# A change to a kernel

A Trainium2 kernel in raw Bass. Each change is traced through the code before it is run; then its result is given, and at the end why.

## The inputs

From the reference program:

~~~python
kernel_name = 'mk_adaln_ffn_d2_seqx_r8_7c649d'
~~~

The reference program's inputs, by name, type and shape:

~~~text
x: float32 [64, 32, 512]
cond_512: float32 [64, 64]
L0_cond_weights: float32 [4, 32, 32, 3]
L0_cond_biases: float32 [4, 32]
L0_cond_mod_w: float32 [4, 32, 64]
L0_cond_mod_b: float32 [4, 32]
L0_ffn_gate_w: float32 [16, 512]
L0_ffn_bias: float32 [16]
L0_ffn_Wg: float32 [16, 256, 512]
L0_ffn_Wu: float32 [16, 256, 512]
L0_ffn_Wd: float32 [16, 512, 256]
L0_ffn_Sg: float32 [256, 512]
L0_ffn_Su: float32 [256, 512]
L0_ffn_Sd: float32 [512, 256]
L1_cond_weights: float32 [4, 32, 32, 3]
L1_cond_biases: float32 [4, 32]
L1_cond_mod_w: float32 [4, 32, 64]
L1_cond_mod_b: float32 [4, 32]
L1_ffn_W_base: float32 [512, 512]
L1_ffn_b_base: float32 [512]
L1_ffn_W_gate: float32 [8, 512]
L1_ffn_A: float32 [8, 16, 512]
L1_ffn_B: float32 [8, 512, 16]
~~~

## The kernel

This version passes the check below. Parts that the changes do not touch are left out, as marked.

~~~python
import numpy as np
from contextlib import ExitStack
import concourse.bass as bass
import concourse.mybir as mybir
P = 128
B, C, L = 64, 32, 512
SPG = P // C
NG = B * C // P
STYLE, LAYERS, TAPS = 64, 4, 3
NTAP = 18
HC = L // P
E0, TOP0, I0 = 16, 4, 256
IC = I0 // P
E1, R1, TOP1 = 8, 16, 2
GU = 2 * I0
PACK = HC * (L + E1 + E1 * R1) + L
DOWN = HC * GU
NPACK = 1 + E0 + 1
TILES = NG * TOP0 + E0
CAP = NG * P
SPARE = E0 * CAP
ROWS = SPARE + E0 * P
PADDED = L + 2
CONV_SCALE = 1.0 / float(np.sqrt(C * TAPS ** 2))
EPS = 1e-8
BLUR = 0.125
C_ID, C_TRI, C_ONE = 0, P, 2 * P
C_E = 3 * P
C_T = C_E + E0
C_P = C_T + TILES
C_SP = C_P + 1
C_FIRST = C_SP + E0
C_END = C_FIRST + E0
def build(nc, a, out):
    F, R, I, U = mybir.dt.float32, mybir.dt.float32r, mybir.dt.int32, mybir.dt.uint32
    ALU, ACT, AX = mybir.AluOpType, mybir.ActivationFunctionType, mybir.AxisListType
    ADD, SUB, MUL = ALU.add, ALU.subtract, ALU.mult
    ds = bass.ds
    ctx = ExitStack()
    with ctx:
        top = [nc.sbuf_base]
        def at(name, shape, dt, offset=None):
            size = int(np.prod(shape[1:])) * 4
            if offset is None:
                offset = (top[0] + 31) // 32 * 32
                top[0] = offset + size
            return nc.alloc_sbuf_tensor_at(name, shape, dt, offset=offset), offset
        def new(name, shape, dt=F):
            return at(name, shape, dt)[0]
# ... lines 50 to 54 left out
        SLOT = 2 * PACK
        in34_end = top[0]
        pack, pack_at = at("pack", [P, 3, 2, PACK], R, (in34_end - SLOT * 4) // 32 * 32)
# ... lines 58 to 62 left out
        raws = [rawp[:, 0, :], raw1[:, :], rawp[:, 1, :]]
# ... lines 64 to 97 left out
        before = new("before", [P, E0])
# ... lines 99 to 111 left out
        bb = new("bb", [P, L])
# ... lines 113 to 127 left out
        hwT = at("hwT", [P, 2, 2, P], R, zT_at)[0]
        yo = at("yo", [P, 2, L], F, prow_at)[0]
# ... lines 130 to 134 left out
        bank = [ctx.enter_context(nc.psum_tensor(f"bank{k}", [P, 512], F)) for k in range(8)]
        xtok = nc.dram_tensor("token_x", (NG * P, L), F).ap()
        ytok = nc.dram_tensor("token_y", (NG * P, L), F).ap()
        xs = nc.dram_tensor("sorted_x", (ROWS, L), F).ap()
        ys = nc.dram_tensor("tile_y", (TILES * P, L), F).ap()
        x1d = nc.dram_tensor("x1_rows", (NG * P, L), F).ap()
        LAST = 4
        RANK = P
        HT = 2 * P
        def place(package):
            return (package + 2) % 3
        def hold(eng, semaphore, count):
            eng.wait_ge(semaphore, count)
            eng.nop(nofuse=True)
        def sem(name):
            return ctx.enter_context(nc.semaphore(name))
# ... lines 151 to 175 left out
        s_low = sem("low_rank_steps")
        s_saved = [sem(f"crow_saved{u}") for u in range(2)]
        s_hot = sem("one_hots")
        s_rank = sem("ranks")
        s_slots = sem("slots_ready")
        s_padi = sem("padding_rows")
        s_yslot = sem("result_rows")
        s_cnt = sem("counts_summed")
        s_route = sem("routing_ready")
        s_pool_in = [sem(f"scatter_rows_in{u}") for u in range(2)]
        s_idx = sem("index_columns")
        s_scat = [sem(f"scattered{u}") for u in range(2)]
        s_padded = sem("padding_scattered")
        s_zero = sem("zero_rows")
        s_raw = [sem(f"raw_pack_in{u}") for u in range(3)]
        s_pk_hi = [sem(f"pack_high{u}") for u in range(3)]
        s_pk = sem("pack_ready")
        s_tx = [sem(f"tile_in{u}") for u in range(2)]
        s_txt = sem("tile_xt")
        s_txh = sem("tile_xt_high")
        s_txl = sem("tile_xt_low")
        s_tup = sem("tile_up")
        s_tsg = sem("tile_silu")
        s_tz = sem("tile_z")
        s_tzt = sem("tile_zt")
        s_tzh = sem("tile_zt_high")
        s_tzl = sem("tile_zt_low")
        s_tdn = sem("tile_down")
        s_ty = sem("tile_y")
        s_tys = [sem(f"tile_saved{u}") for u in range(2)]
        s_gsh = [sem(f"shared_rows_in{u}") for u in range(2)]
# ... lines 207 to 213 left out
        s_ht = sem("low_rank_transposed")
        s_hth = sem("low_rank_high")
        s_htl = sem("low_rank_low")
        s_sum = sem("layer1_sums")
        s_fin = sem("out_rows")
        s_out = [sem(f"out_saved{u}") for u in range(2)]
        block = ctx.enter_context(nc.Block())
        NB = NG // 2
        BANKS = 12
        CREDIT = 2
        def body_loop(eng, body, first=0):
            with eng.Fori(first, NB - 1) as i:
                body(i, False)
            body(NB - 1, True)
        def nothing(k):
            pass
        def staggered(eng, body, late):
            body(0, False, nothing)
            with eng.Fori(1, NB - 1) as i:
                body(i, False, late(i - 1))
            body(NB - 1, True, late(NB - 2))
        @block.sync
        def _(sp):
# ... lines 237 to 243 left out
            sp.dma_start(gbias[:, :], a["gate_bias"]).then_inc(s_const, 16)
            sp.dma_start(bb[:, :], a["base_bias"]).then_inc(s_const, 16)
            for g in range(2):
                sp.dma_start(xrow[:, g, :], a["x"][g]).then_inc(s_x[0][g], 16)
            for u in range(2):
                sp.sem_inc(s_saved[u], 16)
            def chain0(i, last):
                if not last:
                    for u in range(2):
                        sp.wait_ge(s_val[0], BANKS * i + 1 + u)
                        sp.dma_start(xrow[:, u, :], a["x"][ds(2 * i + 2 + u, 1), :, :].rearrange("a p l -> p (a l)"))\
                          .then_inc(s_x[0][u], 16)
                for u in range(2):
                    sp.wait_ge(s_crow[0], 2 * i + u + 1)
                    sp.dma_start(xtok[ds((2 * i + u) * P, P), :], crow[:, u, :]).then_inc(s_saved[u], 16)
            with sp.Fori(0, NB - 1) as i:
                chain0(i, False)
            def load(h, u, src, row, free=True):
                if free:
                    sp.wait_ge(s_txt, 2 * h + u - 1)
                sp.dma_start(tin[:, u, :], src[ds(row, P), :]).then_inc(s_tx[u], 16)
            for u in range(2):
                sp.wait_ge(s_saved[u], 16 * NB)
                load(0, u, xtok, u * P, free=False)
            chain0(NB - 1, True)
            for u in range(2):
                sp.wait_ge(s_saved[u], 16 * (NB + 1))
            with sp.Fori(0, NG // 2 - 1) as i:
                for u in range(2):
                    load(i + 1, u, xtok, (2 * i + 2 + u) * P)
            sp.wait_ge(s_route, 1)
            for u in range(2):
                sp.wait_ge(s_scat[u], 16 * TOP0 * NB)
            sp.wait_ge(s_padded, 16 * E0)
            def block_of(t):
                return sp.value_load(tab[0:1, 1, ds(t, 1)], min_val=0, max_val=SPARE - P)
            for u in range(2):
                load(NG // 2, u, xs, block_of(u))
            with sp.Fori(0, TILES // 2 - 1) as i:
                for u in range(2):
                    load(NG // 2 + i + 1, u, xs, block_of(2 * i + 2 + u))
            sp.wait_ge(s_pk, NPACK)
            def load1(g, u):
                sp.dma_start(xrow[:, u, :], a["x"][ds(g, 1), :, :].rearrange("a p l -> p (a l)"))\
                  .then_inc(s_x[1][u], 16)
                sp.dma_start(gath[:, u, TOP0, :], ytok[ds(g * P, P), :]).then_inc(s_gsh[u], 16)
            def keep_x1(g, u):
                sp.wait_ge(s_comb, g + 1)
                sp.dma_start(x1d[ds(g * P, P), :], xrow[:, u, :]).then_inc(s_x1s[u], 16)
            for u in range(2):
                load1(u, u)
            for u in range(2):
                keep_x1(u, u)
            for u in range(2):
                sp.sem_inc(s_out[u], 16)
            def residual(i):
                for u in range(2):
                    hold(sp, s_x1s[u], 16 * i + 16)
                    sp.wait_ge(s_fin, 2 * i + u + 1)
                    sp.dma_start(res[:, u, :], x1d[ds((2 * i + u) * P, P), :]).then_inc(s_res[u], 16)
            def store_out(i):
                for u in range(2):
                    sp.wait_ge(s_fin, 2 * i + u + 1 + CREDIT)
                    sp.dma_start(out[ds((2 * i + u) * P, P), :], yo[:, u, :]).then_inc(s_out[u], 16)
            def next_in(i):
                for u in range(2):
                    hold(sp, s_x1s[u], 16 * i + 16)
                    sp.wait_ge(s_val[1], BANKS * i + 1 + u)
                    load1(2 * i + 2 + u, u)
                for u in range(2):
                    keep_x1(2 * i + 2 + u, u)
# ... lines 315 to 322 left out
            for u in range(2):
                sp.wait_ge(s_out[u], 16 * (NB + 1))
        def chain_scalar(act, c):
            def body(i, last, late):
                k = 0
                for layer, u, h in ([(0, 0, 0), (0, 1, 0)] + [(1, u, h) for u in range(2) for h in range(2)]
# ... lines 329 to 331 left out
                    b = bank[BANK_OF[layer][u][h]]
                    act.wait_ge(s_split[c], BANKS * i + k)
                    hold(act, s_conv[c], BANKS * i + k)
                    v = val[:, (k + 1) % 2, :]
# ... lines 336 to 345 left out
                if not last:
                    for u in range(2):
                        k += 1
                        act.wait_ge(s_split[c], BANKS * i + k)
                        act.wait_ge(s_x[c][u], 16 * i + 32)
                        if c == 1:
                            act.wait_ge(s_comb, 2 * i + 3 + u)
                        act.activation(val[:, (k + 1) % 2, :], xrow[:, u, :], ACT.Copy,
                                       scale=mod_s[:, c, 0, ds(2 * i + 2 + u, 1)]).then_inc(s_val[c], 1)
                for u in range(2):
                    if c == 0:
# ... lines 357 to 368 left out
        def chain_xt_high(act, c, i):
            for u in range(2):
                act.wait_ge(s_xt[c], 2 * i + u + 1)
                act.activation(xT[:, u, 0, :, :].rearrange("p c t -> p (c t)"), bank[6 + u][:, :], ACT.Copy)\
                   .then_inc(s_xth[c], 1)
        BANK_OF = {0: [[0], [1]], 1: [[2, 3], [4, 5]], 2: [[0, 1], [2, 3]], 3: [[4], [5]]}
        def split(dve, c, n, slot_, dst):
            dve.wait_ge(s_val[c], n)
            dve.tensor_copy(dst(0), val[:, slot_, :]).then_inc(s_hi[c], 1)
            dve.wait_ge(s_hi[c], n)
            dve.tensor_tensor(dst(1), val[:, slot_, :], dst(0).bitcast(F), SUB).then_inc(s_split[c], 1)
        def chain_xt_low(dve, c, i):
            for u in range(2):
                dve.wait_ge(s_xth[c], 2 * i + u + 1)
                dve.tensor_tensor(xT[:, u, 1, :, :].rearrange("p c t -> p (c t)"), bank[6 + u][:, :],
                                  xT[:, u, 0, :, :].rearrange("p c t -> p (c t)").bitcast(F), SUB)\
                   .then_inc(s_xtl[c], 1)
        def chain_vector(dve, c):
            def dst1(u):
                return lambda p: in1[:, u, p, 1:L + 1]
# ... lines 389 to 406 left out
        PARTS = ((0, 0), (0, 1), (1, 0))
        def products(pe, dst, terms, start=True, stop=True):
            n = len(terms) * len(PARTS)
            k = 0
            for lhs, rhs in terms:
                for p, q in PARTS:
                    mm = pe.matmul(dst, lhs(p), rhs(q), start=start and k == 0, stop=stop and k == n - 1)
                    k += 1
            return mm
        def chain_tensor(pe, c):
            def tap(n):
                return lambda p: taps[c][:, p, n, :]
            def body(i, last, late):
                for u in range(2):
                    pe.wait_ge(s_split[c], BANKS * i + 1 + u)
                    products(pe, bank[BANK_OF[0][u][0]][:, :],
                             [(tap(k), lambda p, u=u, k=k: in1[:, u, p, k:k + L]) for k in range(TAPS)])\
                        .then_inc(s_conv[c], 1)
                    late(1 + u)
                for u in range(2):
                    pe.wait_ge(s_split[c], BANKS * i + 3 + u)
                    for h in range(2):
                        products(pe, bank[BANK_OF[1][u][h]][:, :],
                                 [(tap(3 + 4 - 2 * k + h), lambda p, u=u, k=k: in2[:, u, p, k:k + L])
                                  for k in range(TAPS)]).then_inc(s_conv[c], 1)
                    late(4 + 2 * u)
                for u in range(2):
                    pe.wait_ge(s_split[c], BANKS * i + 6 + 2 * u)
                    for h, where in ((0, ((1, 0), (0, 1), (1, 1))), (1, ((0, 1), (1, 1), (0, 2)))):
                        products(pe, bank[BANK_OF[2][u][h]][:, :],
                                 [(tap(9 + k), lambda p, u=u, s=s, q=q: in3[:, u, s, p, q:q + L])
                                  for k, (s, q) in enumerate(where)]).then_inc(s_conv[c], 1)
                    late(8 + 2 * u)
                for u in range(2):
                    pe.wait_ge(s_split[c], BANKS * i + 10 + 2 * u)
                    products(pe, bank[BANK_OF[3][u][0]][:, :],
                             [(tap(12 + r), lambda p, u=u, r=r: in4[:, u, r % 2, p, r // 2:r // 2 + L])
                              for r in range(6)]).then_inc(s_conv[c], 1)
                    late(11 + u)
            return body
        def chain_turn(pe, c, i):
            for u in range(2):
                if c == 0:
                    pe.wait_ge(s_slots, i + 1)
                else:
                    pe.wait_ge(s_fin, 2 * i + u + 1)
                pe.wait_ge(s_crow[c], 2 * i + u + 1)
                for j in range(HC):
                    mm = pe.transpose(bank[6 + u][:, j * P:(j + 1) * P], crow[:, u, j * P:(j + 1) * P], ident)
                mm.then_inc(s_xt[c], 1)
        def XT(u):
            return [(lambda p, j=j: xT[:, u, p, j, :]) for j in range(HC)]
        @block.scalar
        def _(act):
# ... lines 461 to 468 left out
            act.wait_ge(s_scales, 1)
            def gate_tanh(i, first=6):
                for u in range(2):
                    act.wait_ge(s_gate[0], 2 * i + u + 1)
                    act.activation(tg[:, u, :], bank[first + u][:, 0:E0], ACT.Tanh, scale=0.5)\
                       .then_inc(s_tanh, 1)
            def late0(i):
                def late(k):
                    if k == 2:
                        chain_xt_high(act, 0, i)
                    if k == 6:
                        gate_tanh(i)
                return late
# ... lines 482 to 487 left out
            def xt_high(h, u):
                act.wait_ge(s_txt, 2 * h + u + 1)
                act.activation(xT[:, u, 0, :, :].rearrange("p c t -> p (c t)"), bank[6 + u][:, :], ACT.Copy)\
                   .then_inc(s_txh, 1)
            def zt_high(h, u):
                act.wait_ge(s_tzt, 2 * h + u + 1)
                act.activation(zT[:, u, 0, :, :].rearrange("p c t -> p (c t)"), bank[2 + u][:, 0:I0], ACT.Copy)\
                   .then_inc(s_tzh, 1)
            def silu(h, u):
                act.wait_ge(s_tup, 2 * h + u + 1)
                act.activation(sg[:, u, :], bank[u][:, 0:I0], ACT.Silu).then_inc(s_tsg, 1)
            def rows(h, u):
                act.wait_ge(s_tdn, 2 * h + u + 1)
                act.wait_ge(s_tys[u], 16 * h + 16)
                act.activation(ty[:, u, :], bank[4 + u][:, :], ACT.Copy).then_inc(s_ty, 1)
            for u in range(2):
                act.sem_inc(s_tys[u], 16)
            def save(h, u, dst, k):
                hold(act, s_ty, 2 * h + u + 1 + CREDIT)
                act.dma_start(dst[ds(k * P, P), :], ty[:, u, :]).then_inc(s_tys[u], 16)
            def tiles(h0, n, dst):
                xt_high(h0, 0)
                xt_high(h0, 1)
                silu(h0, 0)
                with act.Fori(0, n - 1) as i:
                    h = h0 + i
                    xt_high(h + 1, 0)
                    zt_high(h, 0)
                    silu(h, 1)
                    rows(h, 0)
                    xt_high(h + 1, 1)
                    save(h, 0, dst, 2 * i)
                    zt_high(h, 1)
                    silu(h + 1, 0)
                    rows(h, 1)
                    save(h, 1, dst, 2 * i + 1)
                h = h0 + n - 1
                zt_high(h, 0)
                silu(h, 1)
                rows(h, 0)
                save(h, 0, dst, 2 * n - 2)
                zt_high(h, 1)
                rows(h, 1)
                save(h, 1, dst, 2 * n - 1)
            tiles(0, NG // 2, ytok)
            tiles(NG // 2, TILES // 2, ys)
            def late1(i):
                def late(k):
                    if k == 2:
                        chain_xt_high(act, 1, i)
                    if k == 6:
                        for u in range(2):
                            act.wait_ge(s_lmax, 2 * i + u + 1)
                            act.activation(lg[:, u, 8:16], bank[6 + u][:, 0:E1], ACT.Exp, bias=lg[:, u, 1:2],
                                           accum_out=lg[:, u, 2:3]).then_inc(s_exp, 1)
                    if k == 10:
                        for u in range(2):
                            act.wait_ge(s_ht, 2 * i + u + 1)
                            act.activation(hwT[:, u, 0, :], bank[6 + u][:, HT:HT + P], ACT.Copy).then_inc(s_hth, 1)
                return late
            act.activation(warm[:, 1:2], ident[:, 0:1], ACT.Exp)
# ... lines 549 to 553 left out
        def _(pe):
# ... lines 555 to 571 left out
            pe.wait_ge(s_const, 64)
            def gate(i, first=6):
                for u in range(2):
                    pe.wait_ge(s_xtl[0], 2 * i + u + 1)
                    products(pe, bank[first + u][:, 0:E0],
                             [(x, lambda p, j=j: gateT[:, p, j, :]) for j, x in enumerate(XT(u))])\
                        .then_inc(s_gate[0], 1)
            def ranks(i, b=6):
                pe.wait_ge(s_hot, i + 1)
                for u in range(2):
                    dst = bank[b][:, RANK + u * E0:RANK + (u + 1) * E0]
                    pe.matmul(dst, con[:, C_TRI:C_TRI + P], picked[:, u, :], start=True, stop=False)
                    if u == 1:
                        pe.matmul(dst, con[:, C_ONE:C_ONE + P], picked[:, 0, :], start=False, stop=False)
                    mm = pe.matmul(dst, con[:, C_ONE:C_ONE + P], before[:, :], start=False, stop=True)
                mm.then_inc(s_rank, 1)
            def late0(i):
                def late(k):
                    if k == 2:
                        chain_turn(pe, 0, i)
                    if k == 4:
                        gate(i)
                    if k == 10:
                        ranks(i)
                return late
            staggered(pe, chain_tensor(pe, 0), late0)
            chain_turn(pe, 0, NB - 1)
            gate(NB - 1, LAST)
            def last_ranks():
                pe.wait_ge(s_ty, CREDIT + 2)
                ranks(NB - 1, LAST + 1)
            def total():
                pe.wait_ge(s_slots, NB + 1)
                pe.wait_ge(s_ty, CREDIT + 4)
                pe.matmul(bank[LAST + 1][:, 0:E0], con[:, C_ONE:C_ONE + P], before[:, :], start=True, stop=True)\
                  .then_inc(s_cnt, 1)
            def turn(h, u):
                pe.wait_ge(s_tx[u], 16 * h + 16)
                for j in range(HC):
                    mm = pe.transpose(bank[6 + u][:, j * P:(j + 1) * P], tin[:, u, j * P:(j + 1) * P], ident)
                mm.then_inc(s_txt, 1)
            def up(h, u, package, half):
                ready, where = package
                if half == 0:
                    hold(pe, s_pk, ready)
                    pe.wait_ge(s_txl, 2 * h + u + 1)
                js = range(HC // 2) if half == 0 else range(HC // 2, HC)
                mm = products(pe, bank[u][:, :],
                              [(XT(u)[j], lambda p, j=j: where(p, j * GU)) for j in js],
                              start=half == 0, stop=half == 1)
                if half == 1:
                    mm.then_inc(s_tup, 1)
            def turn_z(h, u):
                pe.wait_ge(s_tz, 2 * h + u + 1)
                for j in range(IC):
                    mm = pe.transpose(bank[2 + u][:, j * P:(j + 1) * P], z[:, u, j * P:(j + 1) * P], ident)
                mm.then_inc(s_tzt, 1)
            def down(h, u, package):
                where = package[1]
                pe.wait_ge(s_tzl, 2 * h + u + 1)
                pe.wait_ge(s_ty, 2 * h + u + 1)
                products(pe, bank[4 + u][:, :],
                         [(lambda p, j=j: zT[:, u, p, j, :], lambda p, j=j: where(p, DOWN + j * L))
                          for j in range(IC)]).then_inc(s_tdn, 1)
            def tiles(h0, n, package, between=()):
                def pair(i):
                    h = h0 + i
                    turn(h + 1, 0)
                    w1 = package(2 * i + 1)
                    up(h, 1, w1, 0)
                    turn_z(h, 0)
                    w0 = package(2 * i)
                    up(h, 1, w1, 1)
                    down(h, 0, w0)
                    turn(h + 1, 1)
                    w2 = package(2 * i + 2)
                    up(h + 1, 0, w2, 0)
                    turn_z(h, 1)
                    up(h + 1, 0, w2, 1)
                    down(h, 1, w1)
                turn(h0, 0)
                turn(h0, 1)
                w0 = package(0)
                up(h0, 0, w0, 0)
                up(h0, 0, w0, 1)
                for k, part in enumerate(between):
                    pair(k)
                    part()
                with pe.Fori(len(between), n - 1) as i:
                    pair(i)
                h = h0 + n - 1
                w0, w1 = package(2 * n - 2), package(2 * n - 1)
                up(h, 1, w1, 0)
                turn_z(h, 0)
                up(h, 1, w1, 1)
                down(h, 0, w0)
                turn_z(h, 1)
                down(h, 1, w1)
            tiles(0, NG // 2, lambda k: (1, lambda p, n: pack[:, place(0), p, n:n + 512]), (last_ranks, total))
            pe.wait_ge(s_route, 1)
            flat = pack[:, :, :, :].rearrange("p s h n -> p (s h n)")
            def chosen(k):
                number = pe.value_load(tab[0:1, 0, ds(k, 1)], min_val=1, max_val=E0)
                off = place(number) * SLOT
                return number + 1, lambda p, n: flat[:, ds(off + (p * PACK + n), 512)]
            tiles(NG // 2, TILES // 2, chosen)
            pe.wait_ge(s_taps[1], 1)
            pe.wait_ge(s_pads, 2)
            pe.wait_ge(s_pk, NPACK)
            W1 = place(NPACK - 1)
            NA = E1 + E1 * R1
            def late1(i):
                def late(k):
                    if k == 2:
                        chain_turn(pe, 1, i)
                    if k == 4:
                        for u in range(2):
                            pe.wait_ge(s_xtl[1], 2 * i + u + 1)
                            products(pe, bank[6 + u][:, 0:NA],
                                     [(x, lambda p, j=j: pack[:, W1, p, HC * L + j * NA:HC * L + (j + 1) * NA])
                                      for j, x in enumerate(XT(u))]).then_inc(s_gate[1], 1)
                    if k == 10:
                        for u in range(2):
                            pe.wait_ge(s_rw, 2 * i + u + 1)
                            pe.transpose(bank[6 + u][:, HT:HT + P], hw[:, u, :], ident).then_inc(s_ht, 1)
                    if k in (11, 12):
                        u = k - 11
                        pe.wait_ge(s_htl, 2 * i + u + 1)
                        products(pe, bank[6 + u][:, :],
                                 [(x, lambda p, j=j: pack[:, W1, p, j * L:(j + 1) * L])
                                  for j, x in enumerate(XT(u))]
                                 + [(lambda p: hwT[:, u, p, :],
                                     lambda p: pack[:, W1, p, HC * (L + NA):HC * (L + NA) + L])])\
                            .then_inc(s_sum, 1)
                return late
            staggered(pe, chain_tensor(pe, 1), late1)
            rest = late1(NB - 1)
            for k in range(BANKS + 1):
                rest(k)
        def build_taps(eng, c, link):
            w, f, u_ = craw[c], cf[c], cu[c]
            eng.tensor_scalar(f[:, 0:3, :], w[:, 0:3, :], CONV_SCALE, None, MUL)
            eng.tensor_scalar(f[:, 9:12, :], w[:, 6:9, :], CONV_SCALE, None, MUL)
            for n, (lay, gain) in enumerate(((1, 2 * BLUR * CONV_SCALE), (3, BLUR * CONV_SCALE))):
                link(eng.tensor_scalar(u_[:, n, 0, :, :], w[:, 3 * lay:3 * lay + 3, :], gain, None, MUL))
                link(eng.tensor_scalar(u_[:, n, 1, :, :], w[:, 3 * lay:3 * lay + 3, :], 3 * gain, None, MUL))
            for n, base in enumerate((3, 12)):
                one, three = u_[:, n, 0, :, :], u_[:, n, 1, :, :]
                t = [f[:, base + r, :] for r in range(6)]
                eng.tensor_copy(t[0], one[:, 0, :])
                eng.tensor_copy(t[5], one[:, 2, :])
                eng.tensor_tensor(t[1], three[:, 0, :], one[:, 1, :], ADD)
                eng.tensor_tensor(t[4], one[:, 1, :], three[:, 2, :], ADD)
                eng.tensor_tensor(t[2], three[:, 0, :], three[:, 1, :], ADD)
                link(eng.tensor_tensor(t[3], three[:, 1, :], three[:, 2, :], ADD))
                link(eng.tensor_tensor(t[2], t[2], one[:, 2, :], ADD))
                link(eng.tensor_tensor(t[3], t[3], one[:, 0, :], ADD))
            link(eng.tensor_copy(taps[c][:, 0, :, :], f[:, :, :]))
            eng.tensor_tensor(taps[c][:, 1, :, :], f[:, :, :], taps[c][:, 0, :, :].bitcast(F), SUB)\
               .then_inc(s_taps[c], 1)
        @block.vector
        def _(dve):
            count = [0]
            def link(ins):
                count[0] += 1
                ins.then_inc(s_chain, 1)
                dve.wait_ge(s_chain, count[0])
            tt, ts = dve.tensor_tensor, dve.tensor_scalar
            def clear_pads():
                for t_ in (in1, in2):
                    v = t_[:, :, :, :].rearrange("p u h n -> p (u h) n")
                    for n in (0, L + 1):
                        dve.memset(v[:, :, n:n + 1].bitcast(F), 0.0)
                for t_ in (in3, in4):
                    v = t_[:, :, :, :, :].rearrange("p u s h n -> p (u s h) n")
                    for n in (0, L + 1):
                        link(dve.memset(v[:, :, n:n + 1].bitcast(F), 0.0))
# ... lines 749 to 796 left out
            STEPS = 10
            def late0(i):
                n = 0
                def step(ins):
                    nonlocal n
                    n += 1
                    ins.then_inc(s_score, 1)
                    hold(dve, s_score, STEPS * i + n)
# ... lines 805 to 823 left out
                def place_rows(b=6):
                    dve.wait_ge(s_rank, i + 1)
                    tt(rank[:, :, :], bank[b][:, RANK:RANK + 2 * E0].rearrange("p (u e) -> p u e", u=2),
                       con[:, C_FIRST:C_FIRST + E0].rearrange("p (a e) -> p a e", a=1)
                       .broadcast_to([P, 2, E0]), ADD)
                    step(tt(before[:, :], before[:, :], picked[:, 0, :], ADD))
                    step(tt(hot[:, :, :, :], hot[:, :, :, :],
                            rank[:, :, :].rearrange("p u (a e) -> p u a e", a=1).broadcast_to(shape), MUL))
                    step(tt(before[:, :], before[:, :], picked[:, 1, :], ADD))
                    step(dve.tensor_reduce(slotf[:, :, :], hot[:, :, :, :], AX.X, ADD))
                    dve.tensor_copy(slot[:, ds(2 * i, 2), :], slotf[:, :, :]).then_inc(s_slots, 1)
                def late(k):
                    if k == 2:
                        chain_xt_low(dve, 0, i)
                    if k == 6:
                        choose()
                    if k == 10:
                        place_rows()
# ... lines 842 to 864 left out
            def plan_starts():
                src, dst, d = 0, 5, 1
                while d < E0:
                    dve.tensor_copy(plan[:, dst, 0:d], plan[:, src, 0:d])
                    link(tt(plan[:, dst, d:E0], plan[:, src, d:E0], plan[:, src, 0:E0 - d], ADD))
                    src, dst, d = dst, dst + 1, 2 * d
                assert src == 8
                link(tt(starts, v[8], n_tiles, SUB))
                dve.memset(plan[:, 9, 0:1], 0.0)
                link(tt(plan[:, 9, 1:E0], starts[:, 0:E0 - 1], starts[:, 1:E0], SUB))
                link(ts(plan[:, 9, 1:E0], plan[:, 9, 1:E0], float(P), float(CAP), MUL, ADD))
            t_iota = con[0:1, C_T:C_T + TILES]
            by_tile = [1, TILES, E0]
            def plan_packages():
                link(tt(cmp_t[:, :, :], t_iota.rearrange("p (t a) -> p t a", a=1).broadcast_to(by_tile),
                        starts[0:1, :].rearrange("p (a e) -> p a e", a=1).broadcast_to(by_tile), ALU.is_ge))
                link(dve.tensor_reduce(tabf[:, 0, :], cmp_t[:, :, :], AX.X, ADD))
            def plan_rows():
                link(tt(cmp_t[:, :, :], cmp_t[:, :, :],
                        plan[0:1, 9, :].rearrange("p (a e) -> p a e", a=1).broadcast_to(by_tile), MUL))
                link(dve.tensor_reduce(tabf[:, 2, :], cmp_t[:, :, :], AX.X, ADD))
            def plan_table():
                link(ts(t0[:, 0:1], v[8][:, E0 - 1:E0], -1.0, None, ADD))
                link(ts(tabf[:, 1, :], t_iota, t0[0:1, 0:1], float(P), ALU.min, MUL))
                link(tt(tabf[:, 1, :], tabf[:, 1, :], tabf[:, 2, :], ADD))
                link(ts(tabf[:, 2, 0:E0], starts[0:1, :], float(NG), None, ADD))
                dve.tensor_copy(tab[:, :, :], tabf[:, :, :]).then_inc(s_route, 1)
                dve.wait_ge(s_route, 1)
            chosen_all = [P, NG, TOP0, E0]
            def plan_results():
                link(ts(t0, starts, float(P), None, MUL))
                link(tt(t0, t0, con[:, C_FIRST:C_FIRST + E0], SUB))
                link(tt(hot_all[:, :, :, :], con[:, C_E:C_E + E0].rearrange("p (a b e) -> p a b e", a=1, b=1)
                        .broadcast_to(chosen_all),
                        topi[:, :, :].rearrange("p g (k a) -> p g k a", a=1).broadcast_to(chosen_all),
                        ALU.is_equal))
            def plan_results_rows():
                link(tt(hot_all[:, :, :, :], hot_all[:, :, :, :],
                        t0.rearrange("p (a b e) -> p a b e", a=1, b=1).broadcast_to(chosen_all), MUL))
                dve.tensor_copy(slots_f[:, :, :], slot[:, :, :])
                link(dve.tensor_reduce(moved[:, :, :], hot_all[:, :, :, :], AX.X, ADD))
                link(tt(moved[:, :, :], moved[:, :, :], slots_f[:, :, :], ADD))
                dve.tensor_copy(yslot[:, :, :], moved[:, :, :]).then_inc(s_yslot, 1)
            def xt_low(h, u):
                dve.wait_ge(s_txh, 2 * h + u + 1)
                tt(xT[:, u, 1, :, :].rearrange("p c t -> p (c t)"), bank[6 + u][:, :],
                   xT[:, u, 0, :, :].rearrange("p c t -> p (c t)").bitcast(F), SUB).then_inc(s_txl, 1)
            def zt_low(h, u):
                dve.wait_ge(s_tzh, 2 * h + u + 1)
                tt(zT[:, u, 1, :, :].rearrange("p c t -> p (c t)"), bank[2 + u][:, 0:I0],
                   zT[:, u, 0, :, :].rearrange("p c t -> p (c t)").bitcast(F), SUB).then_inc(s_tzl, 1)
            def gated(h, u):
                dve.wait_ge(s_tsg, 2 * h + u + 1)
                tt(z[:, u, :], bank[u][:, I0:GU], sg[:, u, :], MUL).then_inc(s_tz, 1)
            def tiles(h0, n, first=None, between=()):
                def pair(h):
                    xt_low(h + 1, 0)
                    zt_low(h, 0)
                    gated(h, 1)
                    xt_low(h + 1, 1)
                    zt_low(h, 1)
                    gated(h + 1, 0)
                xt_low(h0, 0)
                xt_low(h0, 1)
                if first:
                    first()
                gated(h0, 0)
                for k, part in enumerate(between):
                    pair(h0 + k)
                    part()
                if len(between) < n - 1:
                    with dve.Fori(len(between), n - 1) as i:
                        pair(h0 + i)
                h = h0 + n - 1
                zt_low(h, 0)
                gated(h, 1)
                zt_low(h, 1)
            tiles(0, NG // 2, last_choose,
                  (lambda: last_place(LAST + 1), plan_padding, plan_starts, plan_packages, plan_rows, plan_table))
            tiles(NG // 2, TILES // 2, None, (plan_results, plan_results_rows))
            dve.wait_ge(s_pk, NPACK)
            dve.wait_ge(s_tdn, NG + TILES)
            clear_pads()
            dve.tensor_copy(tg[:, 0, 0:1], nil[:, :]).then_inc(s_pads, 1)
            dve.sem_inc(s_fin, CREDIT)
            link(dve.tensor_reduce(wsum[:, :], topv[:, :, 0:TOP0], AX.X, ADD))
            link(ts(wsum[:, :], wsum[:, :], 1e-20, None, ADD))
            link(dve.reciprocal(wsum[:, :], wsum[:, :]))
            link(tt(wtok[:, :, :], topv[:, :, 0:TOP0], wsum[:, :].rearrange("p (g a) -> p g a", a=1)
                    .broadcast_to([P, NG, TOP0]), MUL))
            start1 = count[0] + 2 * TOP0
            LOW_STEPS = 12
            def combine(h, u, step):
                g = 2 * h + u
                dve.wait_ge(s_x[1][u], 16 * h + 16)
                dve.wait_ge(s_gsh[u], 16 * h + 16)
                step(tt(xrow[:, u, :], xrow[:, u, :], gath[:, u, TOP0, :], ADD))
                dve.wait_ge(s_gat[u], 16 * TOP0 * (h + 1))
                for k in range(TOP0):
                    ins = dve.scalar_tensor_tensor(out=xrow[:, u, :], in0=gath[:, u, k, :],
                                                   scalar=wtok[:, ds(g, 1), k], in1=xrow[:, u, :],
                                                   op0=MUL, op1=ADD)
                    if k < TOP0 - 1:
                        step(ins)
                ins.then_inc(s_comb, 1)
            for u in range(2):
                combine(0, u, link)
            chain1 = chain_vector(dve, 1)
            def body1(i, last, late):
                k = 0
                def step(ins):
                    nonlocal k
                    k += 1
                    ins.then_inc(s_chain, 1)
                    hold(dve, s_chain, start1 + 2 * TOP0 * i + k)
                def middle(i_):
                    for u in range(2):
                        combine(i_ + 1, u, step)
                chain1(i, last, late, middle)
            def late1(i):
                n = 0
                def step(ins):
                    nonlocal n
                    n += 1
                    ins.then_inc(s_low, 1)
                    hold(dve, s_low, LOW_STEPS * i + n)
                def largest(u):
                    dve.wait_ge(s_gate[1], 2 * i + u + 1)
                    step(dve.tensor_reduce(lg[:, u, 0:1], bank[6 + u][:, 0:E1], AX.X, ALU.max))
                    ts(lg[:, u, 1:2], lg[:, u, 0:1], -1.0, None, MUL).then_inc(s_lmax, 1)
                def weigh():
                    both = lambda a_, b_: lg[:, :, a_:b_]
                    one = lambda u, a_, b_: lg[:, u, a_:b_]
                    e_iota = con[:, C_E:C_E + E1]
                    def each(make):
                        make(0)
                        step(make(1))
                    dve.wait_ge(s_exp, 2 * i + 2)
                    step(dve.reciprocal(both(3, 4), both(2, 3)))
                    each(lambda u: ts(one(u, 16, 24), one(u, 8, 16), one(u, 3, 4), None, MUL))
                    each(lambda u: dve.max(one(u, 24, 32), one(u, 16, 24)))
                    tt(both(4, 5), both(24, 25), both(25, 26), ADD)
                    each(lambda u: dve.max_index(i8b[:, u, :], one(u, 24, 32), one(u, 16, 24)))
                    dve.reciprocal(both(5, 6), both(4, 5))
                    step(dve.tensor_copy(both(32, 40), i8b[:, :, :]))
                    each(lambda u: ts(one(u, 6, 8), one(u, 24, 26), one(u, 5, 6), None, MUL))
                    for u in range(2):
                        ts(one(u, 40, 48), e_iota, one(u, 32, 33), one(u, 6, 7), ALU.is_equal, MUL)
                    each(lambda u: ts(one(u, 48, 56), e_iota, one(u, 33, 34), one(u, 7, 8), ALU.is_equal, MUL))
                    step(tt(both(56, 64), both(40, 48), both(48, 56), ADD))
                    for u in range(2):
                        tt(hw[:, u, :].rearrange("p (e r) -> p e r", r=R1),
                           bank[6 + u][:, E1:E1 + E1 * R1].rearrange("p (e r) -> p e r", r=R1),
                           one(u, 56, 64).rearrange("p (e a) -> p e a", a=1).broadcast_to([P, E1, R1]), MUL)\
                            .then_inc(s_rw, 1)
                def rank_low(u):
                    dve.wait_ge(s_hth, 2 * i + u + 1)
                    tt(hwT[:, u, 1, :], bank[6 + u][:, HT:HT + P], hwT[:, u, 0, :].bitcast(F), SUB)\
                        .then_inc(s_htl, 1)
                def result(u):
                    dve.wait_ge(s_sum, 2 * i + u + 1)
                    dve.wait_ge(s_out[u], 16 * i + 16)
                    step(tt(yo[:, u, :], bank[6 + u][:, :], bb[:, :], ADD))
                    dve.wait_ge(s_res[u], 16 * i + 16)
                    tt(yo[:, u, :], yo[:, u, :], res[:, u, :], ADD).then_inc(s_fin, 1)
                def late(k):
                    if k == 2:
                        chain_xt_low(dve, 1, i)
                    if k == 6:
                        weigh()
                    for at_, part in ((4, largest), (10, rank_low), (BANKS, result)):
                        if k == at_:
                            for u in range(2):
                                part(u)
                return late
            staggered(dve, body1, late1)
            rest = late1(NB - 1)
            for k in range(BANKS + 1):
                rest(k)
        @block.gpsimd
        def _(pool):
            count = [0]
            def link(ins):
                count[0] += 1
                ins.then_inc(s_pchain, 1)
                pool.wait_ge(s_pchain, count[0])
            pool.wait_ge(s_setup_in[2], 16)
            build_taps(pool, 1, link)
            pool.wait_ge(s_taps[1], 1)
            pool.wait_ge(s_dsum, 1)
            pool.wait_ge(s_taps[0], 1)
            def whole(number):
                return a["packs"][ds(number, 1), :, :].rearrange("a p n -> p (a n)")
            def load_pack(h, b):
                pool.dma_start(raws[b], whole(3 * h + b)).then_inc(s_raw[b], 16)
            def high_pack(h, b):
                pool.dma_start(pack[:, place(b), 0, :], whole(3 * h + b)).then_inc(s_pk_hi[b], 16)
            def split_pack(h, b):
                hold(pool, s_raw[b], 16 * h + 16)
                hold(pool, s_pk_hi[b], 16 * h + 16)
                pool.tensor_tensor(pack[:, place(b), 1, :], raws[b], pack[:, place(b), 0, :].bitcast(F), SUB)\
                    .then_inc(s_pk, 1)
                pool.wait_ge(s_pk, 3 * h + b + 1)
            pool.wait_ge(s_val[0], 1)
            for b in (0, 2):
                load_pack(0, b)
                high_pack(0, b)
            split_pack(0, 0)
            load_pack(1, 0)
            def scatters(i, first=False):
                for u in range(2):
                    g = 2 * i + u
                    if not first:
                        hold(pool, s_scat[u], 16 * TOP0 * i)
                    hold(pool, s_saved[u], 16 * i + 32)
                    pool.dma_start(prow[:, u, :], xtok[ds(g * P, P), :]).then_inc(s_pool_in[u], 16)
                for u in range(2):
                    g = 2 * i + u
                    hold(pool, s_slots, i + 2)
                    pool.tensor_copy(idx[:, u, :], slot[:, ds(g, 1), :].rearrange("p a k -> p (a k)"))\
                        .then_inc(s_idx, 1)
                    pool.wait_ge(s_idx, g + 1)
                    hold(pool, s_pool_in[u], 16 * i + 16)
                    for k in range(TOP0):
                        pool.indirect_dma_start(out=xs,
                                                out_offset=bass.IndirectOffsetOnAxis(ap=idx[:, u, k:k + 1], axis=0),
                                                in_=prow[:, u, :], in_offset=None).then_inc(s_scat[u], 16)
            scatters(0, first=True)
            with pool.Fori(1, NB - 1) as i:
                scatters(i)
            pool.wait_ge(s_conv[0], BANKS * NB)
            pool.wait_ge(s_split[0], BANKS * NB)
            load_pack(0, 1)
            high_pack(0, 1)
# ... lines 1099 to 1108 left out
            def package(h, b, more=True):
                through = pool.value_load(tab[0:1, 2, ds(3 * h + b - 3, 1)], min_val=NG, max_val=NG + TILES)
                hold(pool, s_tdn, through)
                high_pack(h, b)
                if more:
                    load_pack(h + (b + 2) // 3, (b + 2) % 3)
                split_pack(h, b)
# ... lines 1116 to 1123 left out
            def gather(g, u):
                pool.tensor_copy(idx[:, u, :], yslot[:, ds(g, 1), :].rearrange("p a k -> p (a k)"))\
                    .then_inc(s_idx, 1)
                hold(pool, s_idx, NG + g + 1)
                for k in range(TOP0):
                    pool.indirect_dma_start(out=gath[:, u, k, :], out_offset=None, in_=ys,
                                            in_offset=bass.IndirectOffsetOnAxis(ap=idx[:, u, k:k + 1], axis=0))\
                        .then_inc(s_gat[u], 16)
# ... lines 1132 to 1169 left out
    def rows(m, chunks):
        return m.reshape(chunks, P, -1).transpose(1, 0, 2)
# ... lines 1172 to 1175 left out
    def expert(m, wg, wu, wd):
        gu = np.concatenate([rows(wg.T, HC), rows(wu.T, HC)], axis=2)
        packs[m, :, 0:DOWN] = gu.reshape(P, -1)
        packs[m, :, DOWN:DOWN + IC * L] = rows(wd.T, IC).reshape(P, -1)
# ... lines 1180 to 1188 left out
def kernel(x, cond_512, **weights):
    import concourse.bacc as bacc
    from concourse.bass_utils import run_bass_kernel_spmd
    w = {k: np.asarray(v) for k, v in weights.items()}
    arrays = laid_out(np.asarray(x), np.asarray(cond_512), w)
    nc = bacc.Bacc("TRN2", target_bir_lowering=False, num_devices=1)
    a = {k: nc.dram_tensor(f"in_{k}", v.shape, mybir.dt.float32, kind="ExternalInput").ap()
         for k, v in arrays.items()}
    out = nc.dram_tensor("out", (NG * P, L), mybir.dt.float32, kind="ExternalOutput").ap()
    build(nc, a, out)
    r = run_bass_kernel_spmd(nc, [{f"in_{k}": v for k, v in arrays.items()}], core_ids=[0])
    return r.results[0]["out"].reshape(B, C, L)
~~~

## The check

Each version is built for the chip and then run in the instruction-level simulator with its race detector on. The run must end, and the outputs must be finite and agree with the reference within bounds. A version can fail by a data race, a semaphore race, a deadlock, NaN or inf, wrong values, a read of memory that it has not written, or a refusal by the build. The simulator fills memory that was never written with NaN and refuses most reads of bytes that still belong to an earlier tile.

## Change 1, to the kernel above

~~~diff
--- before.py
+++ after.py
@@ -188,7 +188,7 @@
         s_padded = sem("padding_scattered")
         s_zero = sem("zero_rows")
         s_raw = [sem(f"raw_pack_in{u}") for u in range(3)]
-        s_pk_hi = [sem(f"pack_high{u}") for u in range(3)]
+        s_pk_hi = [[sem(f"pack_high{u}{k}") for k in range(2)] for u in range(3)]
         s_pk = sem("pack_ready")
         s_tx = [sem(f"tile_in{u}") for u in range(2)]
         s_txt = sem("tile_xt")
@@ -282,7 +282,7 @@
             with sp.Fori(0, TILES // 2 - 1) as i:
                 for u in range(2):
                     load(NG // 2 + i + 1, u, xs, block_of(2 * i + 2 + u))
-            sp.wait_ge(s_pk, NPACK)
+            sp.wait_ge(s_pk, 2 * NPACK)
             def load1(g, u):
                 sp.dma_start(xrow[:, u, :], a["x"][ds(g, 1), :, :].rearrange("a p l -> p (a l)"))\
                   .then_inc(s_x[1][u], 16)
@@ -667,17 +667,17 @@
                 down(h, 0, w0)
                 turn_z(h, 1)
                 down(h, 1, w1)
-            tiles(0, NG // 2, lambda k: (1, lambda p, n: pack[:, place(0), p, n:n + 512]), (last_ranks, total))
+            tiles(0, NG // 2, lambda k: (2, lambda p, n: pack[:, place(0), p, n:n + 512]), (last_ranks, total))
             pe.wait_ge(s_route, 1)
             flat = pack[:, :, :, :].rearrange("p s h n -> p (s h n)")
             def chosen(k):
                 number = pe.value_load(tab[0:1, 0, ds(k, 1)], min_val=1, max_val=E0)
                 off = place(number) * SLOT
-                return number + 1, lambda p, n: flat[:, ds(off + (p * PACK + n), 512)]
+                return number * 2 + 2, lambda p, n: flat[:, ds(off + (p * PACK + n), 512)]
             tiles(NG // 2, TILES // 2, chosen)
             pe.wait_ge(s_taps[1], 1)
             pe.wait_ge(s_pads, 2)
-            pe.wait_ge(s_pk, NPACK)
+            pe.wait_ge(s_pk, 2 * NPACK)
             W1 = place(NPACK - 1)
             NA = E1 + E1 * R1
             def late1(i):
@@ -695,19 +695,27 @@
                             pe.wait_ge(s_rw, 2 * i + u + 1)
                             pe.transpose(bank[6 + u][:, HT:HT + P], hw[:, u, :], ident).then_inc(s_ht, 1)
                     if k in (11, 12):
-                        u = k - 11
-                        pe.wait_ge(s_htl, 2 * i + u + 1)
-                        products(pe, bank[6 + u][:, :],
-                                 [(x, lambda p, j=j: pack[:, W1, p, j * L:(j + 1) * L])
-                                  for j, x in enumerate(XT(u))]
-                                 + [(lambda p: hwT[:, u, p, :],
-                                     lambda p: pack[:, W1, p, HC * (L + NA):HC * (L + NA) + L])])\
-                            .then_inc(s_sum, 1)
+                        base_products(k - 11, 6)
+                        low_products(i, k - 11, 6)
                 return late
+            def base_products(u, first):
+                products(pe, bank[first + u][:, :],
+                         [(x, lambda p, j=j: pack[:, W1, p, j * L:(j + 1) * L]) for j, x in enumerate(XT(u))],
+                         stop=False)
+            def low_products(i, u, first):
+                pe.wait_ge(s_htl, 2 * i + u + 1)
+                products(pe, bank[first + u][:, :],
+                         [(lambda p: hwT[:, u, p, :], lambda p: pack[:, W1, p, HC * (L + NA):HC * (L + NA) + L])],
+                         start=False).then_inc(s_sum, 1)
             staggered(pe, chain_tensor(pe, 1), late1)
             rest = late1(NB - 1)
-            for k in range(BANKS + 1):
+            for k in range(5):
                 rest(k)
+            for u in range(2):
+                base_products(u, 0)
+            rest(10)
+            for u in range(2):
+                low_products(NB - 1, u, 0)
         def build_taps(eng, c, link):
             w, f, u_ = craw[c], cf[c], cu[c]
             eng.tensor_scalar(f[:, 0:3, :], w[:, 0:3, :], CONV_SCALE, None, MUL)
@@ -942,7 +950,7 @@
             tiles(0, NG // 2, last_choose,
                   (lambda: last_place(LAST + 1), plan_padding, plan_starts, plan_packages, plan_rows, plan_table))
             tiles(NG // 2, TILES // 2, None, (plan_results, plan_results_rows))
-            dve.wait_ge(s_pk, NPACK)
+            dve.wait_ge(s_pk, 2 * NPACK)
             dve.wait_ge(s_tdn, NG + TILES)
             clear_pads()
             dve.tensor_copy(tg[:, 0, 0:1], nil[:, :]).then_inc(s_pads, 1)
@@ -1022,9 +1030,10 @@
                     tt(hwT[:, u, 1, :], bank[6 + u][:, HT:HT + P], hwT[:, u, 0, :].bitcast(F), SUB)\
                         .then_inc(s_htl, 1)
                 def result(u):
+                    first = 0 if isinstance(i, int) and i == NB - 1 else 6
                     dve.wait_ge(s_sum, 2 * i + u + 1)
                     dve.wait_ge(s_out[u], 16 * i + 16)
-                    step(tt(yo[:, u, :], bank[6 + u][:, :], bb[:, :], ADD))
+                    step(tt(yo[:, u, :], bank[first + u][:, :], bb[:, :], ADD))
                     dve.wait_ge(s_res[u], 16 * i + 16)
                     tt(yo[:, u, :], yo[:, u, :], res[:, u, :], ADD).then_inc(s_fin, 1)
                 def late(k):
@@ -1055,16 +1064,19 @@
             pool.wait_ge(s_taps[0], 1)
             def whole(number):
                 return a["packs"][ds(number, 1), :, :].rearrange("a p n -> p (a n)")
+            HALVES = (slice(0, PACK // 2), slice(PACK // 2, PACK))
             def load_pack(h, b):
                 pool.dma_start(raws[b], whole(3 * h + b)).then_inc(s_raw[b], 16)
             def high_pack(h, b):
-                pool.dma_start(pack[:, place(b), 0, :], whole(3 * h + b)).then_inc(s_pk_hi[b], 16)
+                for k, cols in enumerate(HALVES):
+                    pool.dma_start(pack[:, place(b), 0, cols], whole(3 * h + b)[:, cols]).then_inc(s_pk_hi[b][k], 16)
             def split_pack(h, b):
                 hold(pool, s_raw[b], 16 * h + 16)
-                hold(pool, s_pk_hi[b], 16 * h + 16)
-                pool.tensor_tensor(pack[:, place(b), 1, :], raws[b], pack[:, place(b), 0, :].bitcast(F), SUB)\
-                    .then_inc(s_pk, 1)
-                pool.wait_ge(s_pk, 3 * h + b + 1)
+                for k, cols in enumerate(HALVES):
+                    hold(pool, s_pk_hi[b][k], 16 * h + 16)
+                    pool.tensor_tensor(pack[:, place(b), 1, cols], raws[b][:, cols],
+                                       pack[:, place(b), 0, cols].bitcast(F), SUB).then_inc(s_pk, 1)
+                pool.wait_ge(s_pk, 2 * (3 * h + b + 1))
             pool.wait_ge(s_val[0], 1)
             for b in (0, 2):
                 load_pack(0, b)
~~~

### Trace

1. The diff, hunk by hunk.
 - `s_pk_hi` becomes three lists of two semaphores, adding three.
 - SP's, PE's and DVE's waits for `s_pk` at `NPACK` become `2 * NPACK`.
 - PE's shared tiles wait for 2, and `chosen` returns `number * 2 + 2`.
 - PE's chain-1 products are split into `base_products` (bank `first + u`, `stop=False`) and `low_products` (wait on `s_htl`, `start=False`, increment of `s_sum`). `late(11)` and `late(12)` call both on bank 6 + u.
 - The PE tail calls `rest(0..4)`, bases into banks 0 and 1, `rest(10)`, then the low products.
 - DVE `result` reads bank `0 + u` for the last pair and bank `6 + u` otherwise.
 - Pool's `high_pack` issues two half-width DMAs, and `split_pack` two half-width subtractions.

2. Pack counts. With b = 0, h = 0, `split_pack` makes two increments and then waits for `2 * (0 + 0 + 1)` = 2. For package 5 (h = 1, b = 2) the wait is for 12. NPACK is 18, so the end value is 36 = `2 * NPACK`. PE needs package 0 at 2 and package `number` at `2 * number + 2`, which is 4 for number 1 and 34 for number 16. Each is the value after both halves. Could half a package satisfy such a wait? No: odd values are the half-finished ones, and Pool waits for the even value before starting another package's subtractions. The counts close. Lines 1099 to 1108 and 1116 to 1123 are left out; the printed callers go through the changed functions.

3. Pack halves. PACK = 4 · (512 + 8 + 128) + 512 = 3104, so the halves are columns 0 to 1551 and 1552 to 3103, with no gap. Each half has its own semaphore: `hold(pool, s_pk_hi[b][k], 16 * h + 16)` sees one DMA per h, 16 for h = 0 and 32 for h = 1. The Trainium skill's page on DMA warns against two in-flight transfers sharing a semaphore; here they do not. The raw side is waited whole before either half. The casting DMA into float32r stays on Pool, where casts are allowed. All operands of the subtractions are SBUF on Pool, so no PSUM rule is touched. Each Pool subtraction reads and writes matching partitions, so no other core's bytes are needed. This closes.

4. The tail's use of banks 0 and 1. NG = 16, NB = 8. Who last touched these banks? In `BANK_OF`, layer 2 with u = 0 uses 0 and 1. In the last body PE waits for `s_split[1]` at 12 · 7 + 12 = 96 before layer 3 with u = 1, and `rest(2)` also waits for `s_crow[1]` at 15 and 16. The printed part of `chain_scalar` binds `b = bank[BANK_OF[layer][u][h]]`; its evacuation lines are left out, but conv result numbers 7 to 10 feed layer 3's inputs numbered 9 to 12. The split wait therefore covers banks 0 to 3. The xT operands are covered by the waits on `s_xtl[1]` in `rest(4)`. W1 was waited at 36.

5. The tail's accumulation. Bank 0 receives 12 base matmuls, the first with start. Bank 1 receives its own 12. The transposes of `rest(10)` go to banks 6 and 7. The low matmuls then add into banks 0 and 1 with `start=False`; nothing in between clears those banks, so the partial sums survive. `rest` calls with k of 5 to 9, 11 and 12 are skipped; PE has work only at 2, 4, 10, 11 and 12, and the latter two are replaced. DVE's `result` picks banks 0 and 1 only for the closure made by `late1(NB - 1)`, where i is the int 7; the closures in `staggered` have i = 0, a loop value, or 6. The reader and the writer agree. This place holds.

6. The loop's use of bank 6 + u. The old code read
 `pe.wait_ge(s_htl, 2 * i + u + 1)`
 before any of the products. The new order is `base_products(k - 11, 6)` first, then the wait inside `low_products`. The first base matmul has start and writes all 512 columns of bank 6 + u. What is still live there? At `late(10)` PE writes `bank[6 + u][:, HT:HT + P]`, columns 256 to 383, with the transpose of `hw`. ScalarE reads these for `hwT[:, u, 0, :]` after `s_ht`, and VectorE reads them in `rank_low` after `s_hth`, then increments `s_htl`. The removed order was the printed wait that kept PE off the bank until both reads were over.

7. Does another wait cover it? Trip 1 of `staggered` runs body(1) with `late(0)`. After `late(10)` PE meets `pe.wait_ge(s_split[1], 12 + 10)`, runs 18 matmuls into bank 4, and calls `late(11)`, that is, base u = 0 into bank 6. The question is whether split 22 implies `rank_low(0)` done. The call sites of `late` in `chain_vector` are left out, but printed waits bound them. At k = 2 VectorE's `chain_xt_low` needs ScalarE's `s_xth`, hence PE's `chain_turn` at its own `late(2)`, which stands behind PE's wait for split 12i + 2. VectorE's `late(2)` therefore must follow split 2 or it would never return. With the same k numbering, `late(10)` follows split 10 or a later one, so `rank_low` is issued after the split that releases PE. Split 22 then says nothing about it.

8. Other candidate orders. `s_rw`, waited at `late(10)`, is raised by `weigh`, before the transpose, so it covers the reads of columns 0 to 135, not the later reads of columns 256 to 383. The `s_xtl` waits cover earlier reads of the whole bank. PE's program order places the base after its own transpose, and gives nothing about readers on other engines. For u = 1, PE waits for split 12i + 12 before `late(12)`; the printed lines again give no wait on ScalarE's or VectorE's read of bank 7.

9. What follows on the chip model. PE's start matmul into bank 6 columns 0 to 511 and the ScalarE or VectorE read of columns 256 to 383 are unordered accesses to the same bytes. The Trainium skill's PSUM page says an engine reading a bank × quadrant while TensorE writes it collides, so the bank is in conflict as well. The 18 layer-3 matmuls may give the readers time, but a delay is not an ordering, and the race detector judges order. If the write did come first, `hwT` would be built from base products and the results would be wrong; that is the second consequence.

10. Deadlock check. `low_products` waits on `s_htl`, which needs `s_hth` and `s_ht`; all come from work issued earlier, so no cycle forms. `s_sum` still rises once per u and pair. The three extra semaphores are a small growth; the total cannot be formed with lines left out.

11. Weighing. Pack halves, counts and the tail close. The in-loop base products on banks 6 and 7 have lost their only printed order against the reads of the transposed low-rank rows, from pair 0 on. The exact placement of VectorE's `late(10)` is unseen and leaves a small doubt. The forecast is a data race between PE and ScalarE or VectorE in bank 6, met in the second chain-1 body.

Verdict before the run: it fails with a data race (chance of passing: 10 in 100).

### Result

The version failed with a data race.

~~~text
PsumBankConflict: PSUM bank conflict (core 0): PE WRITE(bank6) and the earlier Activation READ(bank6) both use PSUM bank 6, partitions 0-31, and nothing orders them: the earlier instruction is Activation instruction #706 and engine PE is only synchronized with Activation instructions through #703.
Prior Instruction I-1216 : ACT Activation wait:S[low_rank_transposed]>=R[Activation_tmp_1107] out=[dt.float32r@hwT_121_set:[[512, 128], [1, 128]]] in=[dt.float32@bank6_set+256:[[512, 128], [1, 128]], 0, 1, 0] func=ActivationFunctionType.Copy  update:S[low_rank_high]++1
Current Instruction I-3111 :  PE Matmult out=[dt.float32@bank6_set:[[512, 128], [1, 512]]] in=[dt.float32r@pack_55_set+6208:[[18624, 128], [1, 512]], dt.float32r@xT_61_set:[[2048, 128], [1, 128]]] start_tensor_calc=True stop_tensor_calc=False tile_size=(128, 128) tile_position=(0, 0) 
~~~

## Trying a fix

Step 6 found it: the Matmult with start into bank6 is `base_products(k - 11, 6)`; the Activation READ at bank6+256 (`HT`), updating low_rank_high, is unfinished. PE needs `s_htl` before the base products in the loop; the tail's banks 0 and 1 need no such wait.

~~~diff
--- before.py
+++ after.py
@@ -696,4 +696,5 @@
                             pe.transpose(bank[6 + u][:, HT:HT + P], hw[:, u, :], ident).then_inc(s_ht, 1)
                     if k in (11, 12):
+                        pe.wait_ge(s_htl, 2 * i + k - 10)
                         base_products(k - 11, 6)
                         low_products(i, k - 11, 6)
~~~

For k = 11 and 12 the wait is for 2i + 1 and 2i + 2, the old counts, so both reads of bank 6 + u end before the start matmul. The later wait in `low_products` repeats the count and cannot block. The tail keeps its early base products in banks 0 and 1. The remaining risk is a hidden fault there, since the evacuation lines of `chain_scalar` are left out, or in the half packs. Chance of passing: 91 in 100.

The patched version passed the check.

The run confirms that the wait closes the reported conflict in the simulator; the patched version was not run on a chip. The patch cures the fault. It gives up the loop's early base products and keeps those of the tail. In the loop, the second wait in `low_products` is redundant; the tail needs it. The cause's "is unfinished" is too strong: the message says "nothing orders them".

## Why change 1 failed

The rule is the message's: accesses to one PSUM bank and quadrant by two engines need an order. Before the change `pe.wait_ge(s_htl, 2 * i + u + 1)` stood before all the products. `rank_low` raises `s_htl` after its own read, which waits on `s_hth` from ScalarE's read, so one wait covered both readers. The Trainium skill's PSUM page says that overlapping accesses of this kind raise an error and give wrong reads; on a chip this version could end so.

The trace in hindsight. The forecast was right. Steps 6 and 7 decided it, and they hold in this: the old wait on `s_htl` had been the printed order, and the split wait of 22 before the layer-3 products does not replace it. Step 5 has a slip: `staggered` passes `nothing` to `body(0, ...)`, so no closure is made with the int i = 0, only those from `late(i - 1)` and `late(NB - 2)`; its conclusion stands. Step 7's placing of VectorE's `late(10)` ("follows split 10 or a later one") extrapolates from left-out lines. The message settles the doubt for ScalarE's read. It does not name VectorE's read in `rank_low`, but that read is open too: `rank_low` waits on `s_hth`, so an order after it would have covered ScalarE's read as well. Nor does it name the trip, which the forecast put in the second chain-1 body. Step 4 also rests partly on left-out evacuation lines. The patched version retains the pack halves and the tail in banks 0 and 1, and its pass agrees with steps 2 to 5 for the simulator.

To carry over. When an accumulation into a PSUM bank is split so that part of it can start earlier, check that the wait left with the later part was not also what kept the first start matmul off the bank's previous readers.
